# Softmax-denominator reciprocal: its fp16 high and low parts moved from the vector engine to ACT and Pool, with the sums loaded onto 64 partitions

A Trainium2 kernel in raw Bass, reviewed for correctness before it was run.

## The reference

~~~python
import numpy as np
import jax
import jax.numpy as jnp
def _softmax(x, axis=-1):
    return jax.nn.softmax(x, axis=axis)
def _gelu(x):
    return jax.nn.gelu(x, approximate=True)
def _silu(x):
    return jax.nn.silu(x)
def _sigmoid(x):
    return jax.nn.sigmoid(x)
def _layernorm(x, axis=-1, eps=1e-05):
    m = jnp.mean(x, axis=axis, keepdims=True)
    v = jnp.var(x, axis=axis, keepdims=True)
    return (x - m) / jnp.sqrt(v + eps)
def _scatter_add(tgt, idx, src, axis=0):
    return tgt.at[idx].add(src)
def _segment_sum(src, seg, n):
    return jax.ops.segment_sum(src, seg, n)
kernel_name = 'mk_xattn_ffn_d1_seqx_r4_d55149'
def setup_inputs(seed: int=0):
    np.random.seed(seed)
    _w = jnp.asarray
    def _rec_inputs():
        import jax
        import jax.numpy as jnp
        _rk = jax.random.key(seed)
        x = 7.22e-05 + 1 * jax.random.normal(jax.random.fold_in(_rk, 1), (16, 128, 512), jnp.float32)
        _lenS = 128 - jax.random.randint(jax.random.fold_in(_rk, 7), (16,), 0, max(1, 128 // 4) + 1, jnp.int32)
        _lenS2 = 128 - jax.random.randint(jax.random.fold_in(_rk, 8), (16,), 0, max(1, 128 // 4) + 1, jnp.int32)
        _ctx_1024P = jax.random.normal(jax.random.fold_in(_rk, 11), (16, 16, 256), jnp.float32)
        _ctx_1024c = jax.random.dirichlet(jax.random.fold_in(_rk, 511), 0.3 * jnp.ones((16,), jnp.float32), (16, 128))
        _ctx_1024t = jnp.einsum('bsk,bkd->bsd', _ctx_1024c, _ctx_1024P)
        _ctx_1024t = _ctx_1024t * jax.lax.rsqrt(jnp.mean(jnp.square(_ctx_1024t)) + 1e-12) * 0.953939
        ctx_1024 = -1.39393e-06 + 0.999914 * (_ctx_1024t + 0.3 * jax.random.normal(jax.random.fold_in(_rk, 611), (16, 128, 256), jnp.float32))
        fside_BxSx2_0 = jax.random.uniform(jax.random.fold_in(_rk, 12), (16, 128, 2), jnp.float32, 0.0, 0.999707)
        return (x, ctx_1024, fside_BxSx2_0)
    x, ctx_1024, fside_BxSx2_0 = _rec_inputs()
    def _L0_xattn_setup():
        import jax, jax.numpy as jnp
        import numpy as np
        DIM = 512
        CTX_DIM = 256
        N_HEADS = 32
        HEAD_DIM = DIM // N_HEADS
        POS_DIM = 2
        B, N, CTXN = (2, 512, 512)
        ROPE_BASE = 10000.0
        def apply_axial_rope(x, pos):
            b, n, h, d = x.shape
            p = pos.shape[-1]
            dpa = d // p
            half = dpa // 2
            freqs = ROPE_BASE ** (-jnp.arange(half, dtype=x.dtype) / half)
            ang = pos[..., :, None] * freqs
            cos = jnp.cos(ang)[:, :, None, :, :]
            sin = jnp.sin(ang)[:, :, None, :, :]
            xr = x.reshape(b, n, h, p, half, 2)
            x1, x2 = (xr[..., 0], xr[..., 1])
            out = jnp.stack([x1 * cos - x2 * sin, x1 * sin + x2 * cos], axis=-1)
            return out.reshape(b, n, h, d)
        key = jax.random.key(seed)
        ks = jax.random.split(key, 8)
        x = jax.random.normal(ks[0], (B, N, DIM), jnp.float32)
        ctx = jax.random.normal(ks[1], (B, CTXN, CTX_DIM), jnp.float32)
        pos_map = jax.random.uniform(ks[2], (B, N, POS_DIM), jnp.float32)
        ctx_pos_map = jax.random.uniform(ks[3], (B, CTXN, POS_DIM), jnp.float32)
        Wq = jax.random.normal(ks[4], (DIM, DIM), jnp.float32) / np.sqrt(DIM)
        Wkv = jax.random.normal(ks[5], (CTX_DIM, 2 * DIM), jnp.float32) / np.sqrt(CTX_DIM)
        Wout = jax.random.normal(ks[6], (DIM, DIM), jnp.float32) / np.sqrt(DIM)
        bout = jnp.zeros((DIM,), jnp.float32)
        return {'x': x, 'ctx': ctx, 'pos_map': pos_map, 'ctx_pos_map': ctx_pos_map, 'Wq': Wq, 'Wkv': Wkv, 'Wout': Wout, 'bout': bout}
    _L0_xattn_all = _L0_xattn_setup()
    _L0_xattn_in = {k: v for k, v in _L0_xattn_all.items() if k in ('Wq', 'Wkv', 'Wout', 'bout')}
    del _L0_xattn_all
    def _L0_ffn_setup():
        import jax, jax.numpy as jnp
        import numpy as np
        B, S, H = (4, 512, 512)
        I, E, K = (352, 16, 2)
        def _swiglu(x, a, b, c):
            return jax.nn.silu(x @ a.T) * (x @ b.T) @ c.T
        key = jax.random.key(seed)
        ks = jax.random.split(key, 8)
        sc = 0.02
        return {'hidden_states': jax.random.normal(ks[0], (B, S, H), jnp.float32), 'gate_w': jax.random.normal(ks[1], (E, H), jnp.float32) * sc, 'bias': jnp.zeros((E,), jnp.float32), 'shared_w1': jax.random.normal(ks[2], (I, H), jnp.float32) * sc, 'shared_w3': jax.random.normal(ks[3], (I, H), jnp.float32) * sc, 'shared_w2': jax.random.normal(ks[4], (H, I), jnp.float32) * sc, 'w1': jax.random.normal(ks[5], (E, I, H), jnp.float32) * sc, 'w3': jax.random.normal(ks[6], (E, I, H), jnp.float32) * sc, 'w2': jax.random.normal(ks[7], (E, H, I), jnp.float32) * sc}
    _L0_ffn_all = _L0_ffn_setup()
    _L0_ffn_in = {k: v for k, v in _L0_ffn_all.items() if k in ('gate_w', 'bias', 'shared_w1', 'shared_w3', 'shared_w2', 'w1', 'w3', 'w2')}
    del _L0_ffn_all
    return {'x': x, 'ctx_1024': ctx_1024, 'fside_BxSx2_0': fside_BxSx2_0, 'L0_xattn_Wq': _L0_xattn_in['Wq'], 'L0_xattn_Wkv': _L0_xattn_in['Wkv'], 'L0_xattn_Wout': _L0_xattn_in['Wout'], 'L0_xattn_bout': _L0_xattn_in['bout'], 'L0_ffn_gate_w': _L0_ffn_in['gate_w'], 'L0_ffn_bias': _L0_ffn_in['bias'], 'L0_ffn_shared_w1': _L0_ffn_in['shared_w1'], 'L0_ffn_shared_w3': _L0_ffn_in['shared_w3'], 'L0_ffn_shared_w2': _L0_ffn_in['shared_w2'], 'L0_ffn_w1': _L0_ffn_in['w1'], 'L0_ffn_w3': _L0_ffn_in['w3'], 'L0_ffn_w2': _L0_ffn_in['w2']}
def reference(x, ctx_1024, fside_BxSx2_0, L0_xattn_Wq, L0_xattn_Wkv, L0_xattn_Wout, L0_xattn_bout, L0_ffn_gate_w, L0_ffn_bias, L0_ffn_shared_w1, L0_ffn_shared_w3, L0_ffn_shared_w2, L0_ffn_w1, L0_ffn_w3, L0_ffn_w2):
    import jax
    import jax.numpy as jnp
    def _L0_xattn_ref(x, ctx, pos_map, ctx_pos_map, Wq, Wkv, Wout, bout):
        import jax, jax.numpy as jnp
        import numpy as np
        DIM = 512
        CTX_DIM = 256
        N_HEADS = 32
        HEAD_DIM = DIM // N_HEADS
        POS_DIM = 2
        B, N, CTXN = (2, 512, 512)
        ROPE_BASE = 10000.0
        def apply_axial_rope(x, pos):
            b, n, h, d = x.shape
            p = pos.shape[-1]
            dpa = d // p
            half = dpa // 2
            freqs = ROPE_BASE ** (-jnp.arange(half, dtype=x.dtype) / half)
            ang = pos[..., :, None] * freqs
            cos = jnp.cos(ang)[:, :, None, :, :]
            sin = jnp.sin(ang)[:, :, None, :, :]
            xr = x.reshape(b, n, h, p, half, 2)
            x1, x2 = (xr[..., 0], xr[..., 1])
            out = jnp.stack([x1 * cos - x2 * sin, x1 * sin + x2 * cos], axis=-1)
            return out.reshape(b, n, h, d)
        b, n, _ = x.shape
        ctx_n = ctx.shape[1]
        q = (x @ Wq).reshape(b, n, N_HEADS, HEAD_DIM)
        k, v = jnp.split(ctx @ Wkv, 2, axis=-1)
        k = k.reshape(b, ctx_n, N_HEADS, HEAD_DIM)
        v = v.reshape(b, ctx_n, N_HEADS, HEAD_DIM)
        q = apply_axial_rope(q, pos_map)
        k = apply_axial_rope(k, ctx_pos_map)
        scale = 1.0 / np.sqrt(HEAD_DIM).astype(np.float32)
        logits = jnp.einsum('bqhd,bkhd->bhqk', q, k) * scale
        w = jax.nn.softmax(logits, axis=-1)
        attn = jnp.einsum('bhqk,bkhd->bqhd', w, v)
        attn = attn.reshape(b, n, N_HEADS * HEAD_DIM)
        return attn @ Wout + bout
    def _L0_ffn_ref(hidden_states, gate_w, bias, shared_w1, shared_w3, shared_w2, w1, w3, w2):
        import jax, jax.numpy as jnp
        import numpy as np
        B, S, H = (4, 512, 512)
        I, E, K = (352, 16, 2)
        def _swiglu(x, a, b, c):
            return jax.nn.silu(x @ a.T) * (x @ b.T) @ c.T
        orig_shape = hidden_states.shape
        x = hidden_states.reshape(-1, orig_shape[-1])
        T = x.shape[0]
        shared_output = _swiglu(x, shared_w1, shared_w3, shared_w2)
        logits = x @ gate_w.T
        scores = jax.nn.sigmoid(logits)
        routing_scores = scores + bias
        _, topk_idx = jax.lax.top_k(routing_scores, K)
        sel = jnp.take_along_axis(scores, topk_idx, axis=1)
        gating = sel / sel.sum(axis=-1, keepdims=True)
        combine = jnp.zeros((T, E), x.dtype).at[jnp.arange(T)[:, None], topk_idx].add(gating)
        routed_output = jnp.zeros_like(x)
        for e in range(E):
            y = _swiglu(x, w1[e], w3[e], w2[e])
            routed_output = routed_output + combine[:, e:e + 1] * y
        return (shared_output + routed_output).reshape(orig_shape)
    x = x + _L0_xattn_ref(_layernorm(x, axis=-1), ctx_1024, fside_BxSx2_0, fside_BxSx2_0, L0_xattn_Wq, L0_xattn_Wkv, L0_xattn_Wout, L0_xattn_bout)
    x = x + _L0_ffn_ref(_layernorm(x, axis=-1), L0_ffn_gate_w, L0_ffn_bias, L0_ffn_shared_w1, L0_ffn_shared_w3, L0_ffn_shared_w2, L0_ffn_w1, L0_ffn_w3, L0_ffn_w2)
    return x
_drawn_inputs = setup_inputs
def setup_inputs(seed=0):
    import zlib
    import numpy as np
    out = dict(_drawn_inputs(seed))
    spreads = {'L0_xattn_bout': (0.0, 0.1), 'L0_ffn_bias': (0.0, 2.0)}
    factors = {'L0_ffn_gate_w': 8.365}
    for name, (base, spread) in spreads.items():
        noise = np.random.default_rng([zlib.crc32(name.encode()), seed]).standard_normal(out[name].shape)
        drawn = base * np.exp(spread * noise) if base else spread * noise
        out[name] = jnp.asarray(drawn.astype(out[name].dtype))
    for name, factor in factors.items():
        out[name] = (out[name] * factor).astype(out[name].dtype)
    return out
~~~

## The kernel before

This version passed the check below.

Parts that the change does not touch are left out, as marked.

~~~python
from contextlib import ExitStack
from math import pi
import concourse.bass as bass
from concourse import mybir
F32 = mybir.dt.float32
F16 = mybir.dt.float16
U32 = mybir.dt.uint32
I32 = mybir.dt.int32
ACT = mybir.ActivationFunctionType
ALU = mybir.AluOpType
AX_X = mybir.AxisListType.X
P = 128
B = 16
DIM, CTX_DIM = 512, 256
KC, KCC = DIM // P, CTX_DIM // P
HEADS, HD = 32, 16
PAIRS = HEADS // 2
STACK = 4 * HD
CH = 4
NCH = HEADS // CH
HALF = HEADS // 2
RING = 4
PLACED = 8
SUB = 2
COUNTED, TABLED = 6, 12
ROT = HD // 2
E, TOPK = 16, 2
INNER = 352
W13 = 2 * INNER
ICH = [(0, P), (P, P), (2 * P, INNER - 2 * P)]
T = B * P
GROUPS = B * TOPK
LEAST = (T * TOPK) // (SUB * P)
TILES = LEAST + E - 1
SUBS = SUB * TILES
SHARED = B // SUB
EPS = 1e-5
SCALE = HD ** -0.5
W_SCALE = 2.0 ** 8
ROUND = float(3 << 22)
# ... lines 41 to 55 left out
def build(nc, x, ctxT, pos, wq, wkv, wo, bout, gateT, gbias, s13, s2, e13, e2, out):
    with ExitStack() as stack:
        def sb(name, shape, dt=F32):
            return stack.enter_context(nc.sbuf_tensor(name, shape, dt))
        def ps(name, shape, dt=F32):
            return stack.enter_context(nc.psum_tensor(name, shape, dt))
        def sem(name):
            return stack.enter_context(nc.semaphore(name))
        xn2_dram = nc.dram_tensor("xn2_dram", [T, 2 * DIM], F16, kind="Internal").ap()
        xn2T_dram = nc.dram_tensor("xn2T_dram", [T, 2 * DIM], F16, kind="Internal").ap()
        sums_dram = nc.dram_tensor("sums_dram", [HEADS, P], F32, kind="Internal").ap()
# ... lines 67 to 79 left out
        before = sb("before", [P, P], F16)
        ones16 = sb("ones16", [P, P], F16)
        carrier_dve, carrier_pool = sb("carrier_dve", [P, 3]), sb("carrier_pool", [P, 2 * SUB + 1])
        minus_half = sb("minus_half", [P, 1]); eps_of = sb("eps_of", [P, 1])
# ... lines 84 to 90 left out
        stats2, mv2, rstd2 = sb("stats2", [P, 6]), sb("mv2", [P, 2]), sb("rstd2", [P, 1])
        xn = sb("xn", [P, DIM])
        xnT = sb("xnT", [P, 2, KC, P], F16)
        rot = sb("rot", [P, 2 * DIM])
        swp = sb("swp", [P, 2 * DIM])
        used_twice_too = sb("used_twice_too", [P, 10 * DIM])
        kT = used_twice_too[:, 4 * DIM:6 * DIM].bitcast(F16).rearrange("p (m t) -> p m t", t=P)
        qT = used_twice_too[:, 8 * DIM:10 * DIM].bitcast(F16).rearrange("p (m t) -> p m t", t=P)
        vpad = used_twice_too[:, 0:4 * DIM].rearrange("p (b h d) -> p b h d", b=2, h=HEADS)
        spread16 = sb("spread16", [2 * HEADS, CH, P], F16)
        negmax = sb("negmax", [P, 2, STACK], F16)
        negmaxT = sb("negmaxT", [P, P], F16)
        prob = sb("prob", [P, RING, CH * P])
        weighed = sb("weighed", [P, 2, 2, 2 * P])
        values = sb("values", [P, CH, P])
        sums = sb("sums", [HEADS, P])
        recip = sb("recip", [HEADS, P])
        recip16 = sb("recip16", [2 * HEADS, P], F16)
        attn = sb("attn", [P, CH, P])
        attnT = sb("attnT", [P, 2, KC, P], F16)
        xn2 = sb("xn2", [P, 2, DIM])
        xn2T = sb("xn2T", [P, 2, KC, P], F16)
        logits = sb("logits", [P, B, E])
        score = sb("score", [P, B, E])
        routing = sb("routing", [P, B, E])
        best = sb("best", [P, B, 8])
        best_at = sb("best_at", [P, B, 8], U32)
        chosen = sb("chosen", [P, B, TOPK])
        expert_no = sb("expert_no", [P, E])
        mask = sb("mask", [P, GROUPS, E])
        mask16 = sb("mask16", [P, GROUPS, E], F16)
        work = sb("work", [P, GROUPS, E])
# ... lines 123 to 188 left out
        ctx_loaded = sem("ctx_loaded")
        cleared = sem("cleared"); ident_ready = sem("ident_ready"); consts = sem("consts"); zeroed = sem("zeroed")
        trig = sem("trig"); sines = sem("sines"); rot_setup = sem("rot_setup"); tables_ready = sem("tables_ready"); w_bout = sem("w_bout");
        ln1_step = sem("ln1_step"); eps1_added = sem("eps1_added"); eps2_added = sem("eps2_added"); rstd1_ready = sem("rstd1_ready")
        xnT_done = sem("xnT_done"); xnT_hi = sem("xnT_hi"); xnT_lo = sem("xnT_lo")
        q_done = sem("q_done"); k_done = sem("k_done"); v_done = sem("v_done"); v_ready = sem("v_ready")
        turned_q, turned_k = sem("turned_q"), sem("turned_k")
        q_rot, k_rot = sem("q_rot"), sem("k_rot")
        q_hi, k_hi = sem("q_hi"), sem("k_hi")
        q_parts, k_parts = sem("q_parts"), sem("k_parts")
        bias_added = sem("bias_added")
        turning = sem("turning")
        qT_ready = [sem(f"qT_ready{g}") for g in range(2)]; kT_ready = [sem(f"kT_ready{g}") for g in range(2)]
        scored = sem("scored"); max_ready = sem("max_ready")
        negT_done = sem("negT_done"); negT_ready = sem("negT_ready")
        shifted = sem("shifted"); exp_ready = sem("exp_ready")
        pv_done = sem("pv_done"); weighed_kept = sem("weighed_kept"); recip_step = sem("recip_step")
        values_moved = sem("values_moved"); sums_stored = sem("sums_stored"); sums_loaded = sem("sums_loaded")
        spread_done = sem("spread_done"); attn_ready = sem("attn_ready")
        attnT_hi = sem("attnT_hi"); attnT_lo = sem("attnT_lo"); gate_parts = sem("gate_parts")
        wo_done = sem("wo_done"); ln2_step = sem("ln2_step"); rstd2_ready = sem("rstd2_ready")
        xn2T_done = sem("xn2T_done"); xn2T_ready = sem("xn2T_ready")
        xn2_hi = sem("xn2_hi"); xn2_lo = sem("xn2_lo")
        xn2_stored = sem("xn2_stored"); xn2T_stored = sem("xn2T_stored"); gate_done = sem("gate_done"); logits_kept = sem("logits_kept")
        gate_exp = sem("gate_exp"); route = sem("route"); masks_ready = sem("masks_ready")
        counted = sem("counted"); experts_known = sem("experts_known"); slots_known = sem("slots_known")
        gates_known = sem("gates_known")
        placed = sem("placed"); table_made = sem("table_made"); table_ready = sem("table_ready")
        w13_loaded = [sem(f"w13_loaded{n}") for n in range(2)]
        w2_loaded = [sem(f"w2_loaded{n}") for n in range(2)]
        from_copied = sem("from_copied"); to_copied = sem("to_copied")
        hi13 = sem("hi13"); lo13 = sem("lo13")
# ... lines 221 to 225 left out
        by_pair = vpad.rearrange("p b (m a) d -> p b m (a d)", a=2)
        v_part = bass.AP(by_pair.tensor, by_pair.offset, [by_pair.ap[0], [HEADS * 2 * HD, 2], [4 * HD, PAIRS], [2 * HD + 1, 2], [2, HD]])
        ones_part = bass.AP(by_pair.tensor, by_pair.offset + 1, [by_pair.ap[0], [4 * HD, 2 * PAIRS], [2 * HD - 1, 2], [2, HD]])
        q_part = parts[:, 0:HEADS].rearrange("p h (t u d) -> p h t u d", t=2, u=2)
        k_part = parts[:, HEADS:2 * HEADS]
        k_hi_part = bass.AP(k_part.tensor, k_part.offset, [k_part.ap[0], k_part.ap[1], [3 * HD, 2], [1, HD]])
        k_lo_part = k_part[:, :, HD:3 * HD].rearrange("p h (t d) -> p h t d", t=2)
        def twice_each(rows):
            return rows.rearrange("p (h o d) -> p h o d", o=1, d=HD).broadcast_to([P, HEADS, 2, HD])
        def head(c, n):
            return 2 * CH * (c // 2) + 2 * n + c % 2
        def p_scored(c):
            return p_sc[c // 2 % 2 * 2 + c % 2]
        def later(b, n):
            return not isinstance(b, int) or b >= n
        def pipeline(body, eng, first, last, loop_from, loops, ahead=()):
            def step(b, par):
                def on(d, part, *args):
                    if isinstance(b, int) and b + d == 0 and part in ahead:
                        return
                    if not isinstance(b, int) or 0 <= b + d < B:
                        part(b + d, (par + d) % 2, *args)
                body(b, on)
            for b in range(first, loop_from):
# ... lines 250 to 258 left out
        def pairs(body, eng, ahead=None, halves=False):
            kinds = ["shared"] * SHARED + ["routed"] * TILES + [None] * 2
            parts = [(u,) for u in range(SUB)] if halves else [()]
            def one(*args):
                for part in parts:
                    if ahead:
                        ahead(*args, *part)
                    body(*args, *part)
            def two(r, base):
                for u in range(2):
                    one(r * 2 + (base + u), u, ["routed"] * 3)
            def one_if_used(j, *args):
                for part in parts:
                    if ahead and args[-1][2]:
                        with eng.If(count > j + (1 - SHARED)):
                            ahead(j, *args, *part)
                    body(j, *args, *part)
            def some_if_used(pairs_of):
                first, rest = pairs_of[0], pairs_of[1:]
# ... lines 278 to 295 left out
        def _(sp):
# ... lines 297 to 319 left out
                if later(b, 2):
                    sp.wait_ge(ctx_lo, b - 1)
                sp.wait_ge(ctx_loaded, b * 16)
                sp.dma_start(ctx_sb[:, half], ctxT[bass.ds(b, 1)].rearrange("o (c p) t -> p (o c) t", p=P)).then_inc(ctx_loaded, 16)
            def turn_parts(b, par, to, ready, parts_ready, at, half):
                sp.wait_ge(parts_ready, b + 1)
                if later(b, 1):
                    sp.wait_ge(shifted, b * (NCH // 2) - (2 - 2 * half))
                sp.nop().then_inc(turning, 1)
                heads = slice(at + HALF * half, at + HALF * (half + 1))
                sp.dma_start_transpose(to[:, 8 * half:8 * half + 8, :], parts[:, heads, :].rearrange("p h k -> p (h k)")).then_inc(ready[half], 16)
            def store_sums(b, par):
                sp.wait_ge(weighed_kept, b * 2 + 2)
                sp.nop().then_inc(turning, 1)
                if later(b, 1):
                    sp.wait_ge(sums_loaded, b * 16)
                    sp.nop().then_inc(turning, 1)
                for e in range(2):
                    sp.dma_start(sums_dram[e * HALF:(e + 1) * HALF].rearrange("(n c) t -> n (c t)", n=CH),
                                 weighed[1 - e:P:2 * HD, e].rearrange("p c t -> p (c t)")).then_inc(sums_stored, 16)
            def move_values(b, par):
                if later(b, 1):
                    sp.wait_ge(attn_ready, b)
                for e in range(2):
                    sp.dma_start(values[e:P:2].rearrange("p c t -> p (c t)"), weighed[e:P:2, e].rearrange("p c t -> p (c t)")).then_inc(values_moved, 16)
            def load_sums(b, par):
                sp.wait_ge(sums_stored, b * 32 + 32)
                sp.nop().then_inc(turning, 1)
                if later(b, 1):
                    sp.wait_ge(recip_step, b * 3 - 2)
                sp.dma_start(sums[:], sums_dram).then_inc(sums_loaded, 16)
            def turn_q_parts(b, par, half):
                turn_parts(b, par, qT, qT_ready, q_parts, 0, half)
            def turn_k_parts(b, par, half):
                turn_parts(b, par, kT, kT_ready, k_parts, HEADS, half)
            def step(b, on):
                on(1, load_ctx)
                on(-2, turn_k_parts, 1)
                on(-2, turn_q_parts, 1)
                on(-3, store_sums)
                on(-3, load_sums)
                on(-3, move_values)
                on(-6, store_xn2T)
                on(-5, store_xn2)
                on(-1, turn_k_parts, 0)
                on(-1, turn_q_parts, 0)
# ... lines 366 to 386 left out
            FIRST = SHARED // 2
# ... lines 388 to 404 left out
        def _(pe):
# ... lines 406 to 414 left out
            PARTS = [(0, 0), (0, 1), (1, 0)]
# ... lines 416 to 420 left out
            def project_q(b, par, c):
                if c == 0:
                    pe.wait_ge(xnT_lo, b + 1)
                    pe.wait_ge(turned_k, b * 3 + 3)
                    if not later(b, 1):
                        pe.wait_ge(w_lo, KCC + KC)
                mm = product(p_qk[:], xnT, wq16, c, KC - 1)
# ... lines 428 to 462 left out
            def negmax_transpose(b, par):
                pe.wait_ge(max_ready, b * NCH + NCH)
                if not later(b, 4):
                    pe.wait_ge(xnT_lo, b + 2)
                else:
# ... lines 468 to 482 left out
            def weigh_values(b, par, i):
                if i == 0:
                    pe.wait_ge(v_ready, b + 1)
                    if later(b, 1):
                        pe.wait_ge(attn_ready, b)
                if i == 2:
                    pe.wait_ge(weighed_kept, b * 2 + 1)
                pe.wait_ge(exp_ready, b * NCH + (2 * i + 2))
                for c in (2 * i, 2 * i + 1):
                    at = c % 2 * 2 * P + i % 2 * P
                    for n in range(CH):
                        mm = pe.matmul(p_pv[2 * HD * n:2 * HD * (n + 1), at:at + P], vpad[:, par, head(c, n), :], prob[:, c % RING, n * P:(n + 1) * P],
                                       start=(c % 4 == 0), stop=(c % 4 == 3), skip_group_check=True)
                mm.then_inc(pv_done, 1)
            def spread_recip(b, par):
                if not later(b, 1):
                    pe.wait_ge(consts, 1)
                pe.wait_ge(recip_step, b * 3 + 3)
                for i in range(CH):
                    mm = pe.matmul(p_pv[:, i * P:(i + 1) * P], spread16[:, i, :], recip16[:], start=(i == 0), stop=(i == CH - 1), skip_group_check=True)
                mm.then_inc(spread_done, 1)
            def project_out(b, par, c):
                if c == 0:
                    pe.wait_ge(attnT_lo, b + 1)
                    if not later(b, 1):
                        pe.wait_ge(w_lo, KCC + 2 * KC)
                    last_v = B if isinstance(b, int) and b + 3 > B else b + 3
                    pe.wait_ge(v_ready, last_v)
                    if isinstance(b, int) and b + 3 > B:
                        pe.wait_ge(ln2_step, b * 4 - 3)
                mm = product(p_v[:], attnT, wo16, c, KC - 1)
                if c == KC - 1:
                    mm.then_inc(wo_done, 1)
# ... lines 516 to 526 left out
            def gate_logits(b, par):
                pe.wait_ge(xn2T_ready, b + 1)
                if not later(b, 1):
                    pe.wait_ge(gate_parts, 2)
                for c in range(KC):
# ... lines 532 to 611 left out
            def count():
                pe.wait_ge(masks_ready, 1)
                pe.matmul(p_sc[2][:], before[:], mask16[:].rearrange("p g e -> p (g e)"), start=True, stop=False)
                for g in range(GROUPS - 1):
                    rest = GROUPS - 1 - g
                    pe.matmul(p_rank[:, g + 1:GROUPS, :], ones16[:],
                              mask16[:, g:g + 1, :].broadcast_to([P, rest, E]),
                              start=False, stop=(g == GROUPS - 2))
                for g in range(GROUPS):
                    mm = pe.matmul(p_total, ones16[:], mask16[:, g, :], start=(g == 0), stop=(g == GROUPS - 1))
                mm.then_inc(counted, 1)
            def place():
# ... lines 624 to 628 left out
            def pair(j, par, kinds):
                for u in range(SUB):
# ... lines 631 to 637 left out
                    if following[-1]:
                        if not first:
                            gate(*following)
                        if kinds[0] == "shared" and n in (1, 2):
# ... lines 642 to 663 left out
        def _(act):
            def xnT_copy(b, par):
                act.wait_ge(xnT_done, b + 1)
                if later(b, 1):
                    act.wait_ge(q_done, b)
                act.copy(xnT[:, 0], p_tr[:]).then_inc(xnT_hi, 1)
            def v_copy(b, par):
                act.wait_ge(v_done, b + 1)
                if later(b, 2):
                    act.wait_ge(pv_done, b * 4 - 4)
                act.activation(v_part[:, par], p_v[:].rearrange("p (m a d) -> p m a d", a=2, d=HD), ACT.Copy, scale=1 / W_SCALE).then_inc(v_ready, 1)
            def q_high(b, par):
                act.wait_ge(q_rot, b + 1)
                if later(b, 1):
                    act.wait_ge(qT_ready[0], b * 16)
                    act.wait_ge(qT_ready[1], b * 16)
                act.copy(q_part[:, :, :, 0, :], twice_each(rot[:, 0:DIM])).then_inc(q_hi, 1)
            def k_high(b, par):
                act.wait_ge(k_rot, b + 1)
                if later(b, 1):
                    act.wait_ge(kT_ready[0], b * 16)
                    act.wait_ge(kT_ready[1], b * 16)
                act.copy(k_hi_part, twice_each(rot[:, DIM:2 * DIM])).then_inc(k_hi, 1)
            def exp(b, par, c):
                act.wait_ge(shifted, b * (NCH // 2) + (c // 2 + 1))
                if later(b, 1) or c >= RING:
                    act.wait_ge(pv_done, b * 4 + (c // 2 - 1))
                act.activation(prob[:, c % RING, :], p_scored(c)[:], ACT.Exp, scale=SCALE).then_inc(exp_ready, 1)
            def weighed_copy(b, par, half):
                act.wait_ge(pv_done, b * 4 + (2 * half + 2))
                if later(b, 1):
                    act.wait_ge(sums_stored, b * 32)
                    act.wait_ge(values_moved, b * 32)
                act.copy(weighed[:, :, half], p_pv[:].rearrange("p (e n) -> p e n", e=2)).then_inc(weighed_kept, 1)
            def attnT_high(b, par):
                act.wait_ge(attn_ready, b + 1)
                if later(b, 1):
                    act.wait_ge(wo_done, b)
                act.copy(attnT[:, 0], attn[:]).then_inc(attnT_hi, 1)
            def xn2T_copy(b, par):
                act.wait_ge(xn2T_done, b + 1)
                if later(b, 1):
                    act.wait_ge(gate_done, b)
                    act.wait_ge(xn2T_stored, b * 16)
                act.copy(xn2T[:], p_xT).then_inc(xn2T_ready, 1)
            def xn2_high(b, par):
                act.wait_ge(ln2_step, b * 4 + 4)
                if later(b, 1):
                    act.wait_ge(xn2_stored, b * 16)
                if later(b, 2):
                    act.wait_ge(xn2T_done, b - 1)
                act.copy(xn2_parts[:, par, 0], xn2[:, par]).then_inc(xn2_hi, 1)
            def ctx_high(b, par):
                act.wait_ge(ctx_loaded, b * 16 + 16)
                if later(b, 2):
                    act.wait_ge(k_done, b - 1)
                    act.wait_ge(v_done, b - 1)
                act.copy(ctx16[:, par, 0], ctx_sb[:, par]).then_inc(ctx_hi, 1)
            def weights_high(to, rows, chunks, loaded):
                act.wait_ge(loaded, 16)
# ... lines 724 to 749 left out
            def step(b, on):
# ... lines 751 to 758 left out
                on(-3, weighed_copy, 0)
                on(-3, exp, 6)
                on(-3, exp, 7)
                on(-2, v_copy)
                on(0, ctx_high)
                on(-3, weighed_copy, 1)
                on(-1, k_high)
                if isinstance(b, int) and b == B + 2:
                    gate_act(0)
                on(-6, xn2T_copy)
                if isinstance(b, int) and b == B + 1:
                    split_shared13()
                on(-6, keep_logits)
                on(-5, xn2_high)
                on(-1, q_high)
                if isinstance(b, int) and 4 <= b < 4 + KC:
                    act.wait_ge(w_lo, KCC + 2 * KC)
                    act.dma_start(w13[:, 0, b - 4], s13[(b - 4) * P:(b - 3) * P]).then_inc(w_shared, 16)
                if isinstance(b, int) and 4 <= b < 4 + len(ICH):
                    i, k = ICH[b - 4]
                    act.dma_start(w2[0:k, 0, b - 4], s2[i:i + k]).then_inc(w_shared, 16)
                if isinstance(b, int) and b in (2, 3):
                    rows = slice(6, 11) if b == 2 else slice(11, B)
                    act.dma_start(stream[:, rows, :], x_t[:, rows, :]).then_inc(x_later[b - 2], 16)
                if isinstance(b, int) and b == 2:
                    weights_high(wo16, wo_in, KC, w_o)
                    act.wait_ge(w_late, 2 * 16)
                    act.activation(gate16[:, 0], gate_sb[:], ACT.Copy, scale=W_SCALE).then_inc(gate_parts, 1)
                if isinstance(b, int) and b == B + 2:
                    split_shared2()
            def xeT_copy(n, u):
                act.wait_ge(sems.xeT_done, n - (B - 1))
                act.wait_ge(sems.u_done, n - 1)
                act.copy(xeT[:, u], p_xT).then_inc(sems.xeT_ready, 1)
            def gate_act(n):
                act.wait_ge(sems.g_done, n + 1)
# ... lines 795 to 805 left out
            def hT_high(n):
                act.wait_ge(sems.hT_done, n + 1)
                if later(n, 1):
                    act.wait_ge(sems.y_done, n)
                act.copy(hiddenT[:, 0], p_hT.rearrange("p (c t) -> p c t", t=P)).then_inc(sems.hT_hi, 1)
            def w13_high(j, par, c):
                if c == 0:
# ... lines 813 to 869 left out
        def _(dve):
            def ln(step, per, at, b, rows, stats, mv, rstd_ready, rstd, to, part):
                base = b * per + at
                if part == "stats":
                    dve.bn_stats(stats[:], rows).then_inc(step, 1)
                    dve.wait_ge(step, base + 1)
                    dve.memset(carrier_dve[:, at:at + 1], 0.0)
                    dve.bn_aggr(mv[:], stats[:]).then_inc(step, 1)
                else:
                    dve.wait_ge(rstd_ready, b + 1)
                    dve.tensor_scalar(to, rows, mv[:, 0:1], rstd[:, 0:1], ALU.subtract, ALU.mult).then_inc(step, 1)
            def row(b):
                return stream[:, bass.ds(b, 1), :].rearrange("p o d -> p (o d)")
            def ln1_stats(b, par):
                if not later(b, 2):
                    dve.wait_ge(x_early, b * 16 + 16)
                elif not later(b, 4):
                    dve.wait_ge(x_next, 16)
                elif not later(b, 6):
                    dve.wait_ge(x_late, 16)
                else:
# ... lines 891 to 905 left out
            def xnT_low(b, par):
                dve.wait_ge(xnT_hi, b + 1)
                dve.tensor_tensor(xnT[:, 1], p_tr[:], xnT[:, 0], ALU.subtract).then_inc(xnT_lo, 1)
            def weights_low(to, rows, chunks, before_them):
                for c in chunks:
                    dve.wait_ge(w_hi, before_them + c + 1)
                    dve.scalar_tensor_tensor(to[:, 1, c], rows[:, c], W_SCALE, to[:, 0, c], ALU.mult, ALU.subtract).then_inc(w_lo, 1)
            def residual(b, par):
                dve.wait_ge(wo_done, b + 1)
                dve.wait_ge(bias_added, b + 1)
                dve.scalar_tensor_tensor(row(b), p_v[:], 1 / W_SCALE, row(b), ALU.mult, ALU.add).then_inc(ln2_step, 1)
            def turn(rows, at, b, done, turned, kept):
                dve.wait_ge(done, b + 1)
                if later(b, 1):
                    dve.wait_ge(kept, b)
                cos_b = cos_t[:, bass.ds(b, 1), :].broadcast_to([P, HEADS, HD])
                dve.tensor_tensor(rot[:, at:at + DIM].rearrange("p (h d) -> p h d", d=HD), rows.rearrange("p (h d) -> p h d", d=HD), cos_b, ALU.mult).then_inc(turned, 1)
                r4 = rows.rearrange("p (h r two) -> p h r two", two=2, r=ROT)
                s4 = swp[:, at:at + DIM].rearrange("p (h r two) -> p h r two", two=2, r=ROT)
                t4 = sin_t[:, bass.ds(b, 1), :].rearrange("p o (r two) -> p o r two", two=2)
                for side in range(2):
                    dve.tensor_tensor(s4[:, :, :, side], r4[:, :, :, 1 - side], t4[:, :, :, side].broadcast_to([P, HEADS, ROT]), ALU.mult).then_inc(turned, 1)
            def q_turn(b, par):
                turn(p_qk[:], 0, b, q_done, turned_q, q_parts)
# ... lines 930 to 934 left out
            def q_low(b, par):
                dve.wait_ge(q_hi, b + 1)
                dve.tensor_tensor(q_part[:, :, :, 1, :], twice_each(rot[:, 0:DIM]), q_part[:, :, :, 0, :], ALU.subtract).then_inc(q_parts, 1)
            def row_max(b, par, c):
                dve.wait_ge(scored, b * (NCH // 2) + (c // 2 + 1))
                if c == 0 and later(b, 1):
                    dve.wait_ge(negT_done, b)
                at = CH * (c // 2)
                dve.tensor_reduce(negmax[:, c % 2, at:at + CH], p_scored(c)[:].rearrange("p (h t) -> p h t", t=P),
                                  AX_X, ALU.max, negate=True).then_inc(max_ready, 1)
            def neg_copy(b, par):
                dve.wait_ge(negT_done, b + 1)
                if later(b, 1):
                    dve.wait_ge(shifted, b * (NCH // 2))
                dve.tensor_copy(negmaxT[:], p_neg).then_inc(negT_ready, 1)
            def sums_invert(b, par):
                dve.wait_ge(sums_loaded, b * 16 + 16)
                dve.reciprocal(recip[:], sums[:]).then_inc(recip_step, 1)
                dve.wait_ge(recip_step, b * 3 + 1)
                if later(b, 1):
                    dve.wait_ge(spread_done, b)
                if not later(b, 1):
                    dve.wait_ge(consts, 1)
                dve.tensor_tensor(recip16[0:HEADS], recip[:], ones16[0:HEADS, :], ALU.mult).then_inc(recip_step, 1)
                dve.wait_ge(recip_step, b * 3 + 2)
                dve.tensor_tensor(recip16[HEADS:2 * HEADS], recip[:], recip16[0:HEADS], ALU.subtract).then_inc(recip_step, 1)
            def normalise(b, par):
                dve.wait_ge(values_moved, b * 32 + 32)
                dve.wait_ge(spread_done, b + 1)
                if later(b, 1):
                    dve.wait_ge(attnT_lo, b)
                dve.tensor_tensor(attn[:], p_pv[:].rearrange("p (c t) -> p c t", t=P), values[:], ALU.mult).then_inc(attn_ready, 1)
            def w2_low(to, par, c):
                k = ICH[c][1]
                dve.scalar_tensor_tensor(to[1][0:k, 1, c], w2[0:k, par, c], W_SCALE, to[1][0:k, 0, c],
                                         ALU.mult, ALU.subtract).then_inc(lo2, 1)
            def w13_low(to, par, c):
                dve.scalar_tensor_tensor(to[0][:, 1, c], w13[:, par, c], W_SCALE, to[0][:, 0, c],
                                         ALU.mult, ALU.subtract).then_inc(lo13, 1)
            def split_shared13(chunks):
                dve.wait_ge(w_shared, (KC + len(ICH)) * 16)
# ... lines 976 to 1019 left out
            def step(b, on):
# ... lines 1021 to 1046 left out
                if isinstance(b, int) and b == 2:
                    weights_low(wo16, wo_in, range(KC), KCC + KC)
                    dve.wait_ge(gate_parts, 1)
                    dve.scalar_tensor_tensor(gate16[:, 1], gate_sb[:], W_SCALE, gate16[:, 0], ALU.mult, ALU.subtract).then_inc(gate_parts, 1)
                if isinstance(b, int) and b == B + 2:
                    split_shared2()
# ... lines 1053 to 1059 left out
            def hT_low(n):
                dve.wait_ge(sems.hT_hi, n + 1)
                dve.tensor_tensor(hiddenT[:, 1], p_hT.rearrange("p (c t) -> p c t", t=P), hiddenT[:, 0], ALU.subtract).then_inc(sems.hT_lo, 1)
            def y_take(n, u, j, par, kind):
                dve.wait_ge(sems.y_done, n + 1)
                if kind == "shared":
                    if not later(n, 1):
                        dve.wait_ge(out_stored, 16)
                    dve.scalar_tensor_tensor(row(n), p_y[u][:], W_SCALE ** -2, row(n), ALU.mult, ALU.add).then_inc(sems.y_ready, 1)
# ... lines 1069 to 1090 left out
            def routing_scores():
                dve.wait_ge(gate_exp, 1)
                then(dve.tensor_scalar(score[:], score[:], 1.0, None, ALU.add))
                then(dve.reciprocal(score[:], score[:]))
                then(dve.tensor_tensor(routing[:], score[:], each_e(gbias_sb[:], B), ALU.add))
            def choose():
# ... lines 1097 to 1143 left out
            def numbers_of():
                then(dve.tensor_tensor(number_at[:, :, 0, :], in_sub[:], each_sub(token_no), ALU.mult))
            def gates_of(part):
                to, of = ((number_at[:, :, 1, :], gate_hi), (gate_lo_at, gate_lo))[part]
                then(dve.tensor_tensor(to, in_sub[:], each_sub(of), ALU.mult))
                if part == 1:
                    dve.nop().then_inc(placed, 1)
            def tables():
# ... lines 1152 to 1168 left out
            }
            def beside(n, part):
                for do, *args in routing_work.get((n, part), ()):
                    do(*args)
            def w13_next(j, par, chunks):
# ... lines 1174 to 1202 left out
        def _(pool):
# ... lines 1204 to 1212 left out
            def ctx_low(b, par):
                pool.wait_ge(ctx_hi, b + 1)
                pool.tensor_tensor(ctx16[:, par, 1], ctx_sb[:, par], ctx16[:, par, 0], ALU.subtract).then_inc(ctx_lo, 1)
            pool.memset(minus_half[:], -0.5).then_inc(cleared, 1)
            pool.memset(eps_of[:], EPS).then_inc(cleared, 1)
# ... lines 1218 to 1228 left out
            pool.memset(before[:], 1.0).then_inc(cleared, 1)
            pool.memset(ones16[:], 1.0).then_inc(cleared, 1)
            pool.memset(spread16[:], 0.0).then_inc(cleared, 1)
            pool.memset(one_e[:], 1.0).then_inc(cleared, 1)
# ... lines 1233 to 1238 left out
            pool.affine_select(out=before[:], in_=before[:], compare_op=ALU.is_gt, fill=0.0, base=0,
                               pattern=[[1, P]], channel_multiplier=-1).then_inc(cleared, 1)
            def spread_make(part):
                for i in range(CH):
                    to = spread16[:, i, :].rearrange("p (n d e) -> p n d e", d=HD, e=2)
                    pool.affine_select(out=to, in_=to, compare_op=ALU.not_equal, fill=1 / W_SCALE, base=-i - part * HEADS,
                                       pattern=[[-4, 4], [0, HD], [-HEADS // 2, 2]], channel_multiplier=1).then_inc(cleared, 1)
                pool.wait_ge(cleared, 20 + 4 * part)
            def row(b):
                return stream[:, bass.ds(b, 1), :].rearrange("p o d -> p (o d)")
            def bias_add(b, par):
                if not later(b, 1):
                    pool.wait_ge(w_bout, 16)
                pool.wait_ge(ln1_step, b * 3 + 3)
                pool.tensor_tensor(row(b), row(b), bout_sb[:], ALU.add).then_inc(bias_added, 1)
            def q_low(b, par):
                pool.wait_ge(q_hi, b + 1)
                pool.tensor_tensor(q_part[:, :, :, 1, :], twice_each(rot[:, 0:DIM]), q_part[:, :, :, 0, :], ALU.subtract).then_inc(q_parts, 1)
            def k_low(b, par):
                pool.wait_ge(k_hi, b + 1)
                pool.tensor_tensor(k_lo_part, twice_each(rot[:, DIM:2 * DIM]), k_hi_part, ALU.subtract).then_inc(k_parts, 1)
            def q_sum(b, par):
                pool.wait_ge(turned_q, b * 3 + 3)
                pool.tensor_tensor(rot[:, 0:DIM], rot[:, 0:DIM], swp[:, 0:DIM], ALU.add).then_inc(q_rot, 1)
            def k_sum(b, par):
                pool.wait_ge(turned_k, b * 3 + 3)
                pool.tensor_tensor(rot[:, DIM:2 * DIM], rot[:, DIM:2 * DIM], swp[:, DIM:2 * DIM], ALU.add).then_inc(k_rot, 1)
            def attnT_low(b, par):
                pool.wait_ge(attnT_hi, b + 1)
                pool.tensor_tensor(attnT[:, 1], attn[:], attnT[:, 0], ALU.subtract).then_inc(attnT_lo, 1)
            def xn2_low(b, par):
                pool.wait_ge(xn2_hi, b + 1)
                pool.tensor_tensor(xn2_parts[:, par, 1], xn2[:, par], xn2_parts[:, par, 0], ALU.subtract).then_inc(xn2_lo, 1)
            def step(b, on):
                on(-2, k_low)
                on(-2, q_sum)
                on(-6, xn2_low)
                on(-2, q_low)
                on(-1, k_sum)
                on(-4, attnT_low)
                on(0, rstd1_make)
                on(-5, rstd2_make)
                on(0, ctx_low)
                on(-2, bias_add)
                if isinstance(b, int) and b in (1, 2):
                    spread_make(b - 1)
                if isinstance(b, int) and b == 2:
                    pool.nop().then_inc(consts, 1)
            pipeline(step, pool, 0, B + 5, 8, (B - 8) // 2, ahead=[rstd1_make, ctx_low, q_sum, q_low])
            def gather(j, par, u):
                q = (j - SHARED) * SUB + u
                pool.tensor_copy(from_at[:, par, u:u + 1], from_rows[:, bass.ds(q, 1)]).then_inc(from_copied, 1)
                pool.wait_ge(from_copied, q + 1)
                if later(j, SHARED + 1):
# ... lines 1293 to 1325 left out
def kernel(**inputs):
# ... lines 1327 to 1345 left out
    args = {k: nc.dram_tensor(k, v.shape, mybir.dt.from_np(v.dtype), kind="ExternalInput").ap() for k, v in arrays.items()}
    out = nc.dram_tensor("out", (T + P, DIM), F32, kind="ExternalOutput").ap()
# ... lines 1348 to 1351 left out
~~~

## The change

The vector engine made the reciprocal of the softmax sums and both fp16 parts in three dependent instructions. This version loads the 32 rows of sums twice, onto partitions 0–31 and 32–63, and takes one reciprocal over 64 rows. ACT then rounds all 64 rows to fp16, and Pool turns the upper 32 rows into the remainder in place. Three one-step semaphores, `recip_made`, `recip_hi` and `recip_lo`, replace `recip_step`, so the vector engine keeps a single instruction per batch.

~~~diff
--- before.py
+++ after.py
@@ -102,10 +102,10 @@
         negmaxT = sb("negmaxT", [P, P], F16)
         prob = sb("prob", [P, RING, CH * P])
         weighed = sb("weighed", [P, 2, 2, 2 * P])
         values = sb("values", [P, CH, P])
-        sums = sb("sums", [HEADS, P])
-        recip = sb("recip", [HEADS, P])
+        sums = sb("sums", [2 * HEADS, P])
+        recip = sb("recip", [2 * HEADS, P])
         recip16 = sb("recip16", [2 * HEADS, P], F16)
         attn = sb("attn", [P, CH, P])
         attnT = sb("attnT", [P, 2, KC, P], F16)
         xn2 = sb("xn2", [P, 2, DIM])
@@ -201,9 +201,9 @@
         qT_ready = [sem(f"qT_ready{g}") for g in range(2)]; kT_ready = [sem(f"kT_ready{g}") for g in range(2)]
         scored = sem("scored"); max_ready = sem("max_ready")
         negT_done = sem("negT_done"); negT_ready = sem("negT_ready")
         shifted = sem("shifted"); exp_ready = sem("exp_ready")
-        pv_done = sem("pv_done"); weighed_kept = sem("weighed_kept"); recip_step = sem("recip_step")
+        pv_done = sem("pv_done"); weighed_kept = sem("weighed_kept"); recip_made = sem("recip_made"); recip_hi = sem("recip_hi"); recip_lo = sem("recip_lo")
         values_moved = sem("values_moved"); sums_stored = sem("sums_stored"); sums_loaded = sem("sums_loaded")
         spread_done = sem("spread_done"); attn_ready = sem("attn_ready")
         attnT_hi = sem("attnT_hi"); attnT_lo = sem("attnT_lo"); gate_parts = sem("gate_parts")
         wo_done = sem("wo_done"); ln2_step = sem("ln2_step"); rstd2_ready = sem("rstd2_ready")
@@ -331,9 +331,9 @@
             def store_sums(b, par):
                 sp.wait_ge(weighed_kept, b * 2 + 2)
                 sp.nop().then_inc(turning, 1)
                 if later(b, 1):
-                    sp.wait_ge(sums_loaded, b * 16)
+                    sp.wait_ge(sums_loaded, b * 32)
                     sp.nop().then_inc(turning, 1)
                 for e in range(2):
                     sp.dma_start(sums_dram[e * HALF:(e + 1) * HALF].rearrange("(n c) t -> n (c t)", n=CH),
                                  weighed[1 - e:P:2 * HD, e].rearrange("p c t -> p (c t)")).then_inc(sums_stored, 16)
@@ -345,10 +345,11 @@
             def load_sums(b, par):
                 sp.wait_ge(sums_stored, b * 32 + 32)
                 sp.nop().then_inc(turning, 1)
                 if later(b, 1):
-                    sp.wait_ge(recip_step, b * 3 - 2)
-                sp.dma_start(sums[:], sums_dram).then_inc(sums_loaded, 16)
+                    sp.wait_ge(recip_made, b)
+                for part in range(2):
+                    sp.dma_start(sums[part * HEADS:(part + 1) * HEADS], sums_dram).then_inc(sums_loaded, 16)
             def turn_q_parts(b, par, half):
                 turn_parts(b, par, qT, qT_ready, q_parts, 0, half)
             def turn_k_parts(b, par, half):
                 turn_parts(b, par, kT, kT_ready, k_parts, HEADS, half)
@@ -496,9 +497,9 @@
                 mm.then_inc(pv_done, 1)
             def spread_recip(b, par):
                 if not later(b, 1):
                     pe.wait_ge(consts, 1)
-                pe.wait_ge(recip_step, b * 3 + 3)
+                pe.wait_ge(recip_lo, b + 1)
                 for i in range(CH):
                     mm = pe.matmul(p_pv[:, i * P:(i + 1) * P], spread16[:, i, :], recip16[:], start=(i == 0), stop=(i == CH - 1), skip_group_check=True)
                 mm.then_inc(spread_done, 1)
             def project_out(b, par, c):
@@ -699,8 +700,13 @@
                 act.wait_ge(attn_ready, b + 1)
                 if later(b, 1):
                     act.wait_ge(wo_done, b)
                 act.copy(attnT[:, 0], attn[:]).then_inc(attnT_hi, 1)
+            def recip_high(b, par):
+                act.wait_ge(recip_made, b + 1)
+                if later(b, 1):
+                    act.wait_ge(spread_done, b)
+                act.copy(recip16[:], recip[:]).then_inc(recip_hi, 1)
             def xn2T_copy(b, par):
                 act.wait_ge(xn2T_done, b + 1)
                 if later(b, 1):
                     act.wait_ge(gate_done, b)
@@ -770,8 +776,9 @@
                     split_shared13()
                 on(-6, keep_logits)
                 on(-5, xn2_high)
                 on(-1, q_high)
+                on(-3, recip_high)
                 if isinstance(b, int) and 4 <= b < 4 + KC:
                     act.wait_ge(w_lo, KCC + 2 * KC)
                     act.dma_start(w13[:, 0, b - 4], s13[(b - 4) * P:(b - 3) * P]).then_inc(w_shared, 16)
                 if isinstance(b, int) and 4 <= b < 4 + len(ICH):
@@ -947,18 +954,12 @@
                 if later(b, 1):
                     dve.wait_ge(shifted, b * (NCH // 2))
                 dve.tensor_copy(negmaxT[:], p_neg).then_inc(negT_ready, 1)
             def sums_invert(b, par):
-                dve.wait_ge(sums_loaded, b * 16 + 16)
-                dve.reciprocal(recip[:], sums[:]).then_inc(recip_step, 1)
-                dve.wait_ge(recip_step, b * 3 + 1)
-                if later(b, 1):
-                    dve.wait_ge(spread_done, b)
-                if not later(b, 1):
-                    dve.wait_ge(consts, 1)
-                dve.tensor_tensor(recip16[0:HEADS], recip[:], ones16[0:HEADS, :], ALU.mult).then_inc(recip_step, 1)
-                dve.wait_ge(recip_step, b * 3 + 2)
-                dve.tensor_tensor(recip16[HEADS:2 * HEADS], recip[:], recip16[0:HEADS], ALU.subtract).then_inc(recip_step, 1)
+                dve.wait_ge(sums_loaded, b * 32 + 32)
+                if later(b, 1):
+                    dve.wait_ge(recip_lo, b)
+                dve.reciprocal(recip[:], sums[:]).then_inc(recip_made, 1)
             def normalise(b, par):
                 dve.wait_ge(values_moved, b * 32 + 32)
                 dve.wait_ge(spread_done, b + 1)
                 if later(b, 1):
@@ -1262,8 +1263,11 @@
                 pool.tensor_tensor(rot[:, 0:DIM], rot[:, 0:DIM], swp[:, 0:DIM], ALU.add).then_inc(q_rot, 1)
             def k_sum(b, par):
                 pool.wait_ge(turned_k, b * 3 + 3)
                 pool.tensor_tensor(rot[:, DIM:2 * DIM], rot[:, DIM:2 * DIM], swp[:, DIM:2 * DIM], ALU.add).then_inc(k_rot, 1)
+            def recip_low(b, par):
+                pool.wait_ge(recip_hi, b + 1)
+                pool.tensor_tensor(recip16[HEADS:2 * HEADS], recip[HEADS:2 * HEADS], recip16[HEADS:2 * HEADS], ALU.subtract).then_inc(recip_lo, 1)
             def attnT_low(b, par):
                 pool.wait_ge(attnT_hi, b + 1)
                 pool.tensor_tensor(attnT[:, 1], attn[:], attnT[:, 0], ALU.subtract).then_inc(attnT_lo, 1)
             def xn2_low(b, par):
@@ -1273,8 +1277,9 @@
                 on(-2, k_low)
                 on(-2, q_sum)
                 on(-6, xn2_low)
                 on(-2, q_low)
+                on(-4, recip_low)
                 on(-1, k_sum)
                 on(-4, attnT_low)
                 on(0, rstd1_make)
                 on(-5, rstd2_make)
~~~

## The check

The check is the build for the chip, then a run in the instruction-level simulator with its race detector on. The run must end, and the outputs must be finite and agree with the reference within bounds. The ways it can end:

A. it passes
B. a data race: two accesses to the same memory (SBUF, PSUM or DRAM) that nothing orders, a PSUM bank conflict among them
C. a semaphore race: a wait that different increments can meet, or an increment or clear that is not ordered with a wait and can change what the wait sees
D. deadlock or hang: instructions wait on each other for ever, whether the build finds the cycle, the simulator stops, or the run times out
E. NaN or inf turns up in an output or on the way
F. wrong values: finite, but they differ from the reference by more than the check allows
G. a read of memory that was never written or still holds another tile's data, or an access out of bounds
H. the build refuses the kernel: no space, an operand or instruction that the hardware rules do not allow, or a check of the builder such as low-precision accumulation
I. the chip stops the program with an error

## The review, before the run

The order of risk is engine program order first, then buffer reuse, semaphore counts and operand rules.

**`sums` and `sums_dram`.**
- `load_sums` issues two DMAs of +16 each, and `sums_invert` waits for `b * 32 + 32`. That needs both DMAs of this trip and all earlier ones: 32 at b=0, 512 at b=15.
- The next load waits for `recip_made >= b`, so the previous reciprocal has read `sums`.
- `store_sums` waits for `sums_loaded >= b * 32`, so both reads of the DRAM rows are over before they are rewritten.
- No load of b+1 can fill the count for b. Safe.

**`recip`.** The DVE rewrites it after `recip_lo >= b`. Pool's subtraction of b-1 followed `recip_hi >= b`, so the ACT read is covered transitively. Safe.

**`recip16`.**
- ACT rewrites all 64 rows after `spread_done >= b`, when the PE has read the previous ones.
- Pool subtracts in place on rows 32–63 after `recip_hi >= b + 1`.
- The PE waits for `recip_lo >= b + 1`, which implies both writes. Safe.

**`p_pv`.** `spread_recip` overwrites what `weighed_copy` read. The chain `weighed_kept`, `sums_stored`, `sums_loaded`, `recip_made`, `recip_hi`, `recip_lo` still orders the two.

**The dropped `consts` wait on the DVE.** `ones16` is no longer read there. `spread_recip(0)` keeps its own wait, and the DVE inherits that order through `spread_done` in `normalise`.

**Operands.**
- The Pool operands and output all start at partition 32. F32 minus F16 into F16 on Pool is already used by `attnT_low`.
- The doubled row count costs no space per partition, as allocation reserves the bytes on all 128 partitions.
- Two more semaphores fit: roughly 80 are visible, against the 256 on the core in the Trainium skill's overview page, of which some are reserved.

**Values.** Rows 32–63 hold the same sums as rows 0–31, so hi and lo are what they were. All 64 rows of `recip16` are written before the matmul reads them.

**Pool order.**
- `recip_low(s-4)` follows `q_low(s-2)`, whose `q_hi` comes just before `recip_high(s-4)` in ACT step s-1.
- The DVE turns of item s-1 need `k_low(s-2)` and `q_low(s-2)`, and both precede the new wait.
- `rstd1_make(s)` already stood behind `attnT_low(s-4)`, hence behind `normalise(s-4)`. No new cycle there.

**ACT order, the least trusted place.** `on(-3, recip_high)` makes ACT wait at the end of step b for `sums_invert(b-3)`. Nothing the DVE does before that reciprocal may need ACT step b+1.
- `xnT_low(b)` would be such a need, because `xnT_copy(b)` appears to sit in ACT step b+1. The reciprocal has to come before it.
- The tail is tighter. ACT runs `recip_high(B-1)` in step B+2, before its `split_shared2()`. The DVE runs its own `split_shared2()` at the end of its step B+2, and presumably waits there for ACT's high parts.
- If `sums_invert` carries offset -3 on the DVE, its last call is in step B+2, ahead of that split, and all is well.
- If it carries -4, that call is in step B+3. The DVE would then wait for ACT's split while ACT waits for the DVE's reciprocal, a deadlock.

The DVE's list of offsets is not shown. SP runs `store_sums`, `load_sums` and `move_values` at -3, and `recip_high` is given -3. Pool's -4 follows its usual lag of one step behind ACT (`q_high` -1, `q_low` -2). These labels fit a DVE offset of -3 but do not prove it.

The data ordering is closed by lines of code. Only this cross-engine order stays open, and the consistent labels tip it towards a pass.

Chances: A 0.54, B 0.03, C 0.01, D 0.36, E 0.01, F 0.02, G 0.01, H 0.02, I 0.00.

Forecast: A

## The result

The version failed with a data race.

~~~text
RaceCondition: Serialization hazard (Pool instruction with Q7 core 2 reading SBUF partitions 32-47 then Pool instruction with Q7 core 0 reading SBUF partitions 32-47): the earlier instruction is Pool instruction #54 and engine Pool is only synchronized with Pool instructions through #53 when the current instruction issues; two Q7 cores both reading, or both writing, the same 16 SBUF partitions at the same time can corrupt data and hang the Pool engine (seen on trn2 hardware). Make the Pool engine wait for the earlier instruction's completion before it issues the current one.
Earlier instruction:
I-8437 :  PL TensorTensor wait:S[q_hi]>=3 out=[dt.float16@used_twice_set+8208:[[18432, 128], [32, 64], [1, 16]]] in=[dt.float32@rot_set:[[1024, 128], [16, 32], [0, 2], [1, 16]], dt.float16@used_twice_set+8192:[[18432, 128], [32, 64], [1, 16]]] op=AluOpType.subtract  update:S[q_parts]++1
Current instruction:
I-8439 :  PL TensorTensor wait:S[recip_hi]>=1 out=[dt.float16@recip16_set+4096:[[128, 32], [1, 128]]] in=[dt.float32@recip_set+4096:[[128, 32], [1, 128]], dt.float16@recip16_set+4096:[[128, 32], [1, 128]]] op=AluOpType.subtract  update:S[recip_lo]++1
~~~

## The repair

A later version passed the same check. Against the failing version:

~~~diff
--- before.py
+++ after.py
@@ -1259,20 +1259,24 @@
                 pool.wait_ge(k_hi, b + 1)
                 pool.tensor_tensor(k_lo_part, twice_each(rot[:, DIM:2 * DIM]), k_hi_part, ALU.subtract).then_inc(k_parts, 1)
             def q_sum(b, par):
                 pool.wait_ge(turned_q, b * 3 + 3)
                 pool.tensor_tensor(rot[:, 0:DIM], rot[:, 0:DIM], swp[:, 0:DIM], ALU.add).then_inc(q_rot, 1)
             def k_sum(b, par):
                 pool.wait_ge(turned_k, b * 3 + 3)
                 pool.tensor_tensor(rot[:, DIM:2 * DIM], rot[:, DIM:2 * DIM], swp[:, DIM:2 * DIM], ALU.add).then_inc(k_rot, 1)
             def recip_low(b, par):
+                pool.wait_ge(q_parts, min(b + 3, B) if isinstance(b, int) else b + 3)
+                if isinstance(b, int) and b + 3 > B:
+                    pool.wait_ge(xn2_lo, b - 1)
                 pool.wait_ge(recip_hi, b + 1)
                 pool.tensor_tensor(recip16[HEADS:2 * HEADS], recip[HEADS:2 * HEADS], recip16[HEADS:2 * HEADS], ALU.subtract).then_inc(recip_lo, 1)
+                pool.wait_ge(recip_lo, b + 1)
             def attnT_low(b, par):
                 pool.wait_ge(attnT_hi, b + 1)
                 pool.tensor_tensor(attnT[:, 1], attn[:], attnT[:, 0], ALU.subtract).then_inc(attnT_lo, 1)
             def xn2_low(b, par):
                 pool.wait_ge(xn2_hi, b + 1)
                 pool.tensor_tensor(xn2_parts[:, par, 1], xn2[:, par], xn2_parts[:, par, 0], ALU.subtract).then_inc(xn2_lo, 1)
             def step(b, on):
                 on(-2, k_low)
                 on(-2, q_sum)
~~~

## Why

The fault is the new Pool instruction in `recip_low` and its place in the Pool stream:

`pool.tensor_tensor(recip16[HEADS:2 * HEADS], recip[HEADS:2 * HEADS], recip16[HEADS:2 * HEADS], ALU.subtract).then_inc(recip_lo, 1)`

`HEADS` is 32, so this instruction covers 32 partitions starting at partition 32. The report shows the start as `recip_set+4096` with a row of 128 elements, and 4096 / 128 = 32. In this instruction, whose operands all start at partition 32, the tool counts the Q7 cores from that partition. Core 0 therefore reads partitions 32-47 here. In an instruction over 128 partitions from 0, core 2 reads them.

The instruction just before it is such a full one. Pool's step issues `on(-2, q_low)` and then `on(-4, recip_low)`. The earlier report line waits for `q_hi` of 3, so it is `q_low(2)`, in step 4. The current line waits for `recip_hi` of 1, so it is `recip_low(0)`, also in step 4.

Nothing makes Pool wait for `q_low(2)` to complete. Late in its step 3, ACT runs `on(-1, q_high)` for item 2 and then `on(-3, recip_high)` for item 0. `recip_hi` therefore follows `q_high(2)`, the input of `q_low(2)`, and says nothing about the output of `q_low(2)`. Both Pool waits may already be met, and core 0 can finish its share of `q_low(2)` and start `recip_low(0)` while core 2 is still in `q_low(2)`.

The message says Pool is synchronized only through #53. In step 4 `xn2_low` has item -2 and does not run, so the instruction before `q_low(2)` is `q_sum(2)`. Its `q_rot` was awaited by ACT before it raised `q_hi`. That fits #53, though the report does not print instruction #53.

The two instructions use different tensors. The hazard is two cores using the same 16 partitions, not two accesses to the same bytes.

All the added lines of the repair serve this fault:

- `pool.wait_ge(q_parts, min(b + 3, B) if isinstance(b, int) else b + 3)` waits for `q_low(b+2)`, the last Pool instruction before `recip_low(b)`. For b = 0 it needs 3.
- `pool.wait_ge(xn2_lo, b - 1)` covers b = 14 and 15, where no `q_low(b+2)` exists. In step b+4 the preceding Pool instruction is then `xn2_low(b-2)`, which brings `xn2_lo` to b-1: 13 and 14.
- `pool.wait_ge(recip_lo, b + 1)` after the subtraction covers the other side. The next Pool instruction, such as `k_sum`, is over all 128 partitions, and its core 2 could overtake core 0 in partitions 32-47.

These waits do what the message asks and cure the hazard in both directions. The report names only the leading side. No run shows the leading waits without the trailing one, so what the checker says then is not run.

The repair leaves `recip_high`, the two loads and the DVE part untouched. Its pass shows that those parts are sound in this check, including the ACT order.

## On a chip

Harm is possible: the tool message says that two Q7 cores both reading the same 16 partitions at once can corrupt data and hang the Pool engine, and that this was seen on trn2 hardware. The Trainium skill's GPSIMD reference supports the overlap, since it says consecutive Pool instructions are not a barrier between the cores. This kernel itself was not run on a chip.

## The review in hindsight

The review missed the fault and gave its letter 0.03. It held both halves. It wrote "The Pool operands and output all start at partition 32" and took that as an operand rule met. It also wrote "`recip_low(s-4)` follows `q_low(s-2)`, whose `q_hi` comes just before `recip_high(s-4)` in ACT step s-1", and used that only to look for a deadlock. The same sentence was a sign that `recip_hi` carries no news of the completion of `q_low`.

"The data ordering is closed by lines of code" held for the bytes of the tensors, but the review did not ask whether Pool's program order keeps Pool's cores apart. The GPSIMD reference says it does not. Every other compute instruction printed in Pool's step starts at partition 0. `recip_low` is the one that is shifted, with no wait on its Pool neighbour before or after. The page's plain ownership rule would put partitions 32-47 on core 2 in both instructions; that the cores count from the first partition is plain only from the tool message.

The least trusted place, the ACT order against the DVE, was sound: the repaired version keeps it and passes.

## What to carry to other kernels

When work moves to Pool, look at the start partition of each instruction as well as its data. By the tool's account, a Pool instruction that starts at another partition than its neighbours, and overlaps their partitions, can put other Q7 cores on the same partitions, and program order does not hold those cores apart. Check that Pool waits for the completion of the Pool instructions before it, and for its own completion before the next ones, even where the tensors differ. Check the first and last trips too, where the usual neighbour is absent.
